# A change to a kernel

A Trainium2 kernel in raw Bass. Each change is traced through the code before it is run; then its result is given, and at the end why.

## The inputs

The reference program's inputs, by name, type and shape:

~~~text
x: float32 [2, 1024, 256]
cond_256: float32 [2, 64]
L0_cond_q_right: float32 [4, 64]
L0_cond_spectral_gate: float32 [1, 1, 1, 64]
L1_cond_Wq: float32 [256, 256]
L1_cond_Wk: float32 [256, 256]
L1_cond_Wv: float32 [256, 256]
L1_cond_Wo: float32 [256, 256]
L1_cond_g1w: float32 [256, 64]
L1_cond_g1b: float32 [256]
L1_cond_b1w: float32 [256, 64]
L1_cond_b1b: float32 [256]
L1_cond_g2w: float32 [256, 64]
L1_cond_g2b: float32 [256]
L1_cond_b2w: float32 [256, 64]
L1_cond_b2b: float32 [256]
L1_cond_gate_w: float32 [1024, 256]
L1_cond_hid_w: float32 [1024, 256]
L1_cond_out_w: float32 [256, 1024]
~~~

## The kernel

This version passes the check below. Parts that the changes do not touch are left out, as marked.

~~~python
import concourse.bass as bass
from concourse import mybir
from contextlib import ExitStack
P = 128
BATCH, SEQ, D = 2, 1024, 256
HEADS, DH = 16, 16
HIDDEN = 1024
QUAT = D // 4
DT = 64
TOK = BATCH * SEQ
NT = TOK // P
CT = 4
CW = CT * P
NCH = NT // CT
BCH = NCH // BATCH
KT = D // P
GH = 4
NG = BATCH * HEADS // GH
LT = SEQ // P
HALF = 512
NHALF = SEQ // HALF
QT = HALF // P
VW = DH + 1
Q_PARTS = (0, 0, 1)
K_PARTS = (0, 1, 0)
PROD_ROWS = DH * len(K_PARTS)
ALL_ROWS = PROD_ROWS + 2
ROWS = 64
PAIRS = GH // 2
# ... lines 30 to 36 stand in the diff
DIRECT = 2
COEFS = 39
QEPS, NEPS = 1e-8, 1e-6
def build(nc, xt, cond, coef, wt, gwt, ft, out):
# ... lines 41 to 43 left out
    with ctx:
        def sb(name, shape, dt, scope=None):
            return (scope or ctx).enter_context(nc.sbuf_tensor(name, shape, dt))
        def sem(name):
            return ctx.enter_context(nc.semaphore(name))
        ident = sb("ident", [P, P], f32)
        x1 = sb("x1", [P, NT, D], f32)
        attn = sb("attn", [P, NT, D], f32)
        wo_hi, wo_lo = (sb(f"wo_{s}", [P, KT, D], f32r) for s in ("hi", "lo"))
        gb = sb("gb", [P, BATCH, 8], f32)
        sumsq = sb("sumsq", [P, 2, NT], f32)
        ms = sb("ms", [P, 2, NT], f32)
        inv_rms = sb("inv_rms", [P, 2, NT], f32)
        neg_half = sb("neg_half", [P, CT], f32)
        squares = sb("squares", [P, 2, D], bf16)
# ... lines 59 to 61 left out
        o_raw = sb("o_raw", [P, CT, GH, VW], f32)
# ... lines 63 to 88 left out
        prob = [sb(f"prob{i}", [P, HALF], f32, scope_b) for i in range(PR)]
        ot = sb("ot", [P, HALF], f32, scope_b)
# ... lines 91 to 95 left out
        at_hi = sb("at_hi", [P, KT, CW], f32r, scope_b)
        at_lo = sb("at_lo", [P, KT, CW], f32r, scope_b)
        xs2 = sb("xs2", [P, CT, D], f32, scope_b)
        yn_f = sb("yn_f", [P, KT, CW], f32, scope_b)
        yn_hi = [sb(f"yn_hi{i}", [P, KT, CW], f32r, scope_b) for i in range(BCH)]
        yn_lo = [sb(f"yn_lo{i}", [P, KT, CW], f32r, scope_b) for i in range(BCH)]
# ... lines 102 to 108 left out
        psum = ctx.enter_context(nc.psum_tensor("psum", [P, 8, 512], f32))
        scr_qk = nc.dram_tensor("scr_qk", (2, 2, D, TOK), f32, kind="Internal").ap()
        scr_max = nc.dram_tensor("scr_max", (NG * NHALF, 2, GH * QT, P), f32, kind="Internal").ap()
        plan, bank_total = {}, [0] * 8
        before = {}
# ... lines 114 to 119 left out
        NSTEP = NG * NHALF * LT
        UNITS = NG * GH * LT
        GU = GH * LT
        HU = GH * QT
        T_AT = 2
        def unit(u):
            half, pair, t, e = u % GU // HU, u % HU // (2 * QT), u % (2 * QT) // 2, u % 2
            return u // GU, e, pair, half * QT + t
# ... lines 128 to 144 stand in the diff
        def side_items(step):
# ... lines 146 to 153 stand in the diff
            return items
        last_output = ("O", NG * NHALF - 1)
        max_no = {}
        for item in [("max", u) for u in range(HU + LEAD)] + [i for step in range(NSTEP) for i in max_items(step)]:
# ... lines 158 to 166 stand in the diff
        early = [("W", 0), ("L0", 0), ("SC", 0), ("L0", 1), ("xs_T", 0), ("SC", 1), ("L0", 2),
                 ("QK", 0, 0), ("QK", 0, 1), ("xs_T", 1), ("W", 1), ("SC", 2)]
        early += [("SEL", w, pair, 0) for pair in range(PAIRS) for w in (1, 0)]
        early += [("QK", 1, 0), ("QK", 1, 1), ("V", 0, 0), ("V", 0, 1)]
        early += [("SEL", w, pair, 1) for pair in range(PAIRS) for w in (1, 0)]
        tail = [("L0", 3), ("SC", 3), ("QK", 0, 2), ("QK", 0, 3), ("xs_T", 2), ("V", 1, 0), ("V", 1, 1),
# ... lines 173 to 183 stand in the diff
        def direct(c, j):
            return c < BCH and j < DIRECT
        qk_tiles = [step[1:] for step in prep if step[0] == "QK"]
        qk_no = {tile: i for i, tile in enumerate(qk_tiles)}
        rest_no = {tile: i for i, tile in enumerate(tile for tile in qk_tiles if not direct(*tile))}
# ... lines 189 to 195 left out
        for step in prep:
# ... lines 197 to 218 left out
        for step in fin:
# ... lines 220 to 247 left out
        ms_ready = sem("ms_ready")
        inv_ready = sem("inv_ready")
# ... lines 250 to 259 left out
        max_filled = [sem(f"max_filled{e}") for e in range(2)]
        max_used = sem("max_used")
        ones_loaded = sem("ones_loaded")
        o_cleared = sem("o_cleared")
# ... lines 264 to 269 stand in the diff
        nmax_hi_ready = sem("nmax_hi_ready")
# ... lines 271 to 284 stand in the diff
        h_hi_ready = sem("h_hi_ready")
        h_lo_ready = sem("h_lo_ready")
        h_used = sem("h_used")
        stored = sem("stored")
        def wait_filled(eng, *key):
            eng.wait_ge(tile_filled, plan[key][0] + 1)
        def wait_evacuated(eng, *key):
            eng.wait_ge(evacuated[plan[key][1]], plan[key][2])
        def wait_bank(eng, *key):
            if before[key]:
                eng.wait_ge(evacuated[plan[key][1]], before[key])
        def bank_of(*key):
            return psum[:, plan[key][1], :]
        def free_sem(*key):
            return evacuated[plan[key][1]]
        def max_slot(item):
# ... lines 301 to 307 stand in the diff
            return gb[:, b, i:i + 1]
        def wait_h_used(eng, n):
            c, ht = ffn_units[n]
            if ht == HT - 1:
                wait_filled(eng, "out", c, CT - 1)
            else:
                eng.wait_ge(h_used, c * (HT - 1) + ht + 1)
        def wait_item(eng, *item):
            eng.wait_ge(max_used, max_no[item] + 1)
# ... lines 317 to 324 stand in the diff
            r, i = n // 2, n % 2
            if r < 4:
# ... lines 327 to 337 stand in the diff
        def wait_preparation(eng):
            wait_filled(eng, *last_use[NCH - 1][1])
            eng.wait_ge(parts_ready, len(rest_no))
            for j in range(4):
                wait_saved(eng, j, NCH - 1)
                wait_saved(eng, j, NCH - 2)
        block = ctx.enter_context(nc.Block())
        @block.sync
        def _(sp):
# ... lines 347 to 370 left out
            def load_stack(g):
                b, hg = g // (NG // BATCH), g % (NG // BATCH)
                if g >= SLOTS:
                    sp.wait_ge(pv_done, (g - SLOTS + 1) * NHALF * LT)
                for j in (hg // 2 * 2, hg // 2 * 2 + 1):
                    for c in range(BCH):
                        wait_saved(sp, j, b * BCH + c)
                ch, tok = slice(hg * GH * DH, (hg + 1) * GH * DH), slice(b * SEQ, (b + 1) * SEQ)
                for w, (stack, parts) in enumerate(((q_st, Q_PARTS), (k_st, K_PARTS))):
                    for i, part in enumerate(parts):
                        src = scr_qk[w, part, ch, tok].rearrange("(p e d) t -> e d p t", e=2, d=DH)
                        for e in range(2):
                            row = ROWS * e + DH * i
                            sp.dma_start(stack[g % SLOTS][row:row + DH, :, :].bitcast(f32), src[e]
                                         ).then_inc(stack_loaded[g % SLOTS], 16)
            def load_max(n):
# ... lines 387 to 390 left out
                src = scr_max[n].rearrange("a (e p t) l -> e a p (t l)", e=2, p=PAIRS)
# ... lines 392 to 395 left out
            for step in prep:
                what, rest = step[0], step[1:]
                if what == "L0" and rest[0] + 2 < NCH:
                    wait_filled(sp, "L0", rest[0], 1)
                    load_x(rest[0] + 2)
                elif what == "QK":
                    save_parts(*rest)
                    if rest == (1, 1):
                        load_stack(1)
                elif step == ("item", ("pair", 0, 1)):
# ... lines 406 to 412 stand in the diff
                load_max(NHALF * g - 1)
                load_max(NHALF * g)
            load_max(NHALF * NG - 1)
            def store(c, first, last):
                for tt in range(first, last):
                    wait_evacuated(sp, "out", c, tt)
                rows = slice((c % BCH) * CW + first * P, (c % BCH) * CW + last * P)
                sp.dma_start(out[c // BCH, rows, :].rearrange("(t p) d -> p t d", p=P),
                             attn[:, c * CT + first:c * CT + last, :]).then_inc(stored, 16)
# ... lines 422 to 425 left out
            sp.wait_ge(stored, 16 * (NCH - 1 + CT))
        @block.gpsimd
        def _(pool):
# ... lines 429 to 438 left out
            nc.gpsimd.memset(v_sb[:, :, :, DH:VW], 1.0).then_inc(consts_ready, 1)
            def low_weights(i):
                pool.wait_ge(w_hi_ready, i + 1)
                hi, lo = (w_hi[:, i, :, :], w_lo[:, i, :, :]) if i < 3 else (wo_hi[:, :, :], wo_lo[:, :, :])
                nc.gpsimd.tensor_tensor(lo, w_raw[:, i, :, :], hi.bitcast(f32), ALU.subtract).then_inc(w_lo_ready, 1)
            def low_part(c):
                for kt in range(KT):
                    pool.wait_ge(xn_hi_ready, KT * c + kt + 1)
                    nc.gpsimd.tensor_tensor(xn_lo[c % 2][:, kt, :], xf[:, kt, :],
                                            xn_hi[c % 2][:, kt, :].bitcast(f32), ALU.subtract
                                            ).then_inc(xn_lo_ready, 1)
            def inverse_root(norm, c):
                pool.wait_ge(ms_ready, NCH * norm + c + 1)
                t = slice(c * CT, (c + 1) * CT)
                nc.gpsimd.tensor_tensor(inv_rms[:, norm, t], ms[:, norm, t], neg_half[:, :], ALU.pow
                                        ).then_inc(inv_ready, 1)
            def add_residuals(c):
# ... lines 456 to 462 stand in the diff
                wait_e_used(pool, "T", n)
                if n:
                    pool.wait_ge(nmax_saved, 16 * n)
                nc.gpsimd.tensor_copy(nmax_t[:, 0, :], nmax_raw[:, :]).then_inc(nmax_hi_ready, 1)
                pool.wait_ge(nmax_hi_ready, n + 1)
                nc.gpsimd.tensor_tensor(nmax_t[:, 1, :], nmax_raw[:, :], nmax_t[:, 0, :].bitcast(f32),
                                        ALU.subtract).then_inc(nmax_split, 1)
# ... lines 470 to 486 left out
            def normalise(n):
# ... lines 488 to 494 left out
                ).then_inc(o_normed, 1)
            wait_preparation(pool)
            for step in range(NSTEP):
                if step in fw_steps:
# ... lines 499 to 502 left out
                    nc.gpsimd.tensor_tensor(fw_dst(n, 1), f_raw[:, n % 2, :], fw_dst(n, 0).bitcast(f32), ALU.subtract
                                            ).then_inc(fw_ready, 1)
                for item in side_items(step):
                    if item[0] == "O":
# ... lines 507 to 541 stand in the diff
                elif step[0] == "SC":
                    inverse_root(1, step[1])
                elif step[0] == "WO" and step[2] == 1:
                    c = step[1]
                    for pair in range(2):
                        wait_evacuated(pool, "WO", c, pair)
                    add_residuals(c)
                elif step[0] == "y_T":
                    low_part2(step[1], step[2])
                elif step[0] == "F" and 1 <= step[1] <= len(ffn_units):
                    n = step[1] - 1
                    pool.wait_ge(h_hi_ready, n + 1)
                    nc.gpsimd.tensor_tensor(h_lo[n % 3][:, :], h_f[n % 2][:, :], h_hi[n % 3][:, :].bitcast(f32),
                                            ALU.subtract).then_inc(h_lo_ready, 1)
        @block.scalar
        def _(act):
# ... lines 558 to 560 left out
            def sum_squares(norm, t, src):
                n = norm * NT + t
                if n >= 2:
                    act.wait_ge(squares_done, n - 1)
                nc.scalar.activation(squares[:, n % 2, :], src, ACT.Square, accum_out=sumsq[:, norm, t:t + 1]
                                     ).then_inc(squares_done, 1)
            def square_tokens(c):
                for pair in range(2):
                    wait_filled(act, "L0", c, pair)
                    for i in range(2):
                        sum_squares(0, c * CT + 2 * pair + i, bank_of("L0", c, pair)[:, i * D:(i + 1) * D])
            def norm_affine(norm, c, kt):
# ... lines 573 to 582 stand in the diff
                nc.scalar.activation((yn_f if norm else xf)[:, kt, :], bank_of(*key), ACT.Identity,
                                     scale=gb_col(b, norm, 0, kt), bias=gb_col(b, norm, 1, kt)
                                     ).then_inc(free_sem(*key), 1)
            def part1(c, j):
                n = rest_no.get((c, j))
                wait_filled(act, "QK", c, j)
                if c >= (2 if j < DIRECT else 1):
                    wait_saved(act, j, c - (2 if j < DIRECT else 1))
                scale = 1.0 if j % 2 else DH ** -0.5
                nc.scalar.activation(qk_parts[part_buffer(c, j)][:, 0, :], bank_of("QK", c, j), ACT.Copy, scale=scale
                                     ).then_inc(part1_ready, 1)
                if n is not None:
                    if n >= 3:
                        act.wait_ge(parts_ready, n - 2)
                    nc.scalar.activation(qk_rest[n % 3][:, :], bank_of("QK", c, j), ACT.Copy, scale=scale
                                         ).then_inc(free_sem("QK", c, j), 1)
            def copy_maxima(n, src):
                if n:
                    act.wait_ge(nmax_split, n)
                return nc.scalar.activation(nmax_raw[:, :], src[0:HU, 0:P], ACT.Copy)
            for step in prep:
# ... lines 604 to 616 left out
                elif what == "SC" and rest[0] >= DVE_CHUNKS:
# ... lines 618 to 622 left out
                    for i in range(CT):
                        n = c * CT + i
                        last = nc.scalar.activation(xs[c % 2][:, i, :], x1[:, n, :], ACT.Copy,
                                                    scale=inv_rms[:, 0, n:n + 1])
# ... lines 627 to 647 left out
                                         ACT.Copy).then_inc(free_sem("V", c, pair), 1)
                elif step == ("item", ("T", 0)):
                    wait_filled(act, "T", 0)
                    copy_maxima(0, bank_of("T", 0)).then_inc(free_sem("T", 0), 1)
            def copy_outputs(n, src):
                if n:
                    act.wait_ge(o_normed, n)
                o = src.rearrange("p (t h d) -> p t h d", t=CT, h=GH)
                return nc.scalar.activation(o_raw[:, :, :, :], o[:, :, :, 0:VW], ACT.Copy)
            def copy_o_bank(o, part):
                cols = slice(part * (HALF // 2), (part + 1) * (HALF // 2))
                if part:
                    act.wait_ge(pv_done, LT * (o + 1))
                else:
                    act.wait_ge(o_half_done, o + 1)
                    if o:
                        act.wait_ge(side_filled, side_no["O", o - 1] + 1)
                nc.scalar.activation(ot[:, cols], O_BANK[:, cols], ACT.Copy).then_inc(o_copied, 1)
# ... lines 666 to 715 stand in the diff
                        act.wait_ge(fw_ready, 2 * r)
                    act.dma_start(f_raw[:, :, :].rearrange("p a n -> p (a n)"), ft[:, r, :]).then_inc(f_loaded, 16)
            def high_hidden(n):
                wait_evacuated(act, "hid", n)
                if n >= 3:
                    wait_h_used(act, n - 3)
                nc.scalar.activation(h_hi[n % 3][:, :], h_f[n % 2][:, :], ACT.Copy).then_inc(h_hi_ready, 1)
            for step in fin:
                what, rest = step[0], step[1:]
                if what == "O":
                    wait_filled(act, *step)
                    copy_outputs(rest[0], bank_of(*step)).then_inc(free_sem(*step), 1)
                elif what == "a_T":
                    c, kt = rest
                    wait_filled(act, "a_T", c, kt)
                    nc.scalar.activation(at_hi[:, kt, :], bank_of("a_T", c, kt), ACT.Copy).then_inc(at_hi_ready, 1)
# ... lines 732 to 749 left out
        def _(dve):
# ... lines 751 to 781 left out
            for k, (a, b, op) in enumerate(((1, 2, ALU.add), (3, 2, ALU.subtract), (1, 3, ALU.subtract),
                                            (2, 1, ALU.subtract))):
                last = nc.vector.tensor_tensor(tmp[:, :, k:k + 1], r(a), r(b), op)
# ... lines 785 to 800 left out
            for b in range(BATCH):
# ... lines 802 to 804 left out
                last = nc.vector.tensor_tensor(gb[:, b, :], gb[:, b, :], qc[:, 7:15], ALU.add)
            last.then_inc(gb_ready, 1)
            def mean_squares(norm, c):
                t = slice(c * CT, (c + 1) * CT)
                nc.vector.tensor_scalar(ms[:, norm, t], sumsq[:, norm, t], 1.0 / D, NEPS, ALU.mult, ALU.add
                                        ).then_inc(ms_ready, 1)
            def scale_tokens(norm, c, src, dst, ready):
                dve.wait_ge(inv_ready, NCH * norm + c + 1)
                for i in range(CT):
                    n = c * CT + i
                    last = nc.vector.tensor_scalar(dst[:, i, :], src[:, n, :], inv_rms[:, norm, n:n + 1], None,
                                                   ALU.mult)
                last.then_inc(ready, 1)
            def copy_tokens(c):
                for pair in range(2):
                    t = c * CT + 2 * pair
                    dve.wait_ge(squares_done, t + 2)
                    nc.vector.tensor_copy(x1[:, t:t + 2, :], bank_of("L0", c, pair).rearrange("p (t d) -> p t d", t=2)
                                          ).then_inc(free_sem("L0", c, pair), 1)
            def item_of_max_slot(item):
                what, n = item[0], item[1]
                slot = max_slot(item)
                dve.wait_ge(max_filled[unit(item[1])[1]], item[1] // 2 + 1)
                if what == "max":
                    b, (_, e, pair, t) = n // HU % 2, unit(n)
# ... lines 830 to 835 stand in the diff
                    dve.wait_ge(o_normed, n)
                nc.vector.reciprocal(rsum[:, :, :, :], o_raw[:, :, :, DH:VW]).then_inc(rsum_ready, 1)
            for step in prep:
                what, rest = step[0], step[1:]
                if what == "L0" and rest[0] < NCH - 1:
                    copy_tokens(rest[0])
                elif what == "SC":
# ... lines 843 to 845 left out
                    dve.wait_ge(squares_done, CT * (c + 1))
                    mean_squares(0, c)
                    if c < DVE_CHUNKS:
                        for pair in range(2):
                            wait_evacuated(dve, "L0", c, pair)
# ... lines 851 to 862 left out
                elif what == "QK" and direct(*rest):
# ... lines 864 to 866 left out
                    nc.vector.scalar_tensor_tensor(out=parts[:, 1, :], in0=bank_of("QK", c, j),
                                                   scalar=1.0 if j % 2 else DH ** -0.5,
                                                   in1=parts[:, 0, :].bitcast(f32), op0=ALU.mult, op1=ALU.subtract
                                                   ).then_inc(free_sem("QK", c, j), 1)
                elif what == "SEL" and rest[0] == 1:
                    _, pair, c = rest
                    wait_filled(dve, *step)
                    nc.vector.tensor_scalar(k_st[0][:, pair, c * CW:(c + 1) * CW], bank_of(*step), ones_col[:, 0:1], None,
                                            ALU.add).then_inc(free_sem(*step), 1)
# ... lines 876 to 880 left out
            nc.vector.memset(O_BANK, 0.0).then_inc(o_cleared, 1)
            for s in range(NSTEP):
                for i, item in enumerate(max_items(s)):
# ... lines 884 to 891 stand in the diff
                    reciprocal_sums(rest[0])
# ... lines 893 to 899 stand in the diff
                if what == "WO":
                    c, pair = rest
                    t = c * CT + 2 * pair
                    wait_filled(dve, "WO", c, pair)
                    nc.vector.tensor_tensor(attn[:, t:t + 2, :], bank_of("WO", c, pair).rearrange("p (t d) -> p t d", t=2),
                                            x1[:, t:t + 2, :], ALU.add).then_inc(free_sem("WO", c, pair), 1)
                    continue
                if what == "SC":
                    c = rest[0]
                    dve.wait_ge(squares_done, NT + CT * (c + 1))
# ... lines 910 to 912 left out
                if what == "y_T":
                    c, kt = rest
                    wait_evacuated(dve, "y_T", c, kt)
# ... lines 916 to 933 left out
        def _(pe):
# ... lines 935 to 952 left out
            def split_product(dst, stationary, moving, first=True, last=True):
                passes = [(s, m) for (sh, sl), (mh, ml) in zip(stationary, moving)
                          for s, m in ((sl, mh), (sh, ml), (sh, mh))]
                for i, (s, m) in enumerate(passes):
                    ins = nc.tensor.matmul(dst, s, m, start=first and i == 0, stop=last and i == len(passes) - 1)
# ... lines 958 to 981 left out
            def do_pair(*units):
                items = [("max", u) for u in units]
# ... lines 984 to 1003 left out
            def transpose_maxima(n, dst):
                wait_item(pe, "max", HU * n + HU - 1)
                return nc.tensor.transpose(dst[0:HU, 0:P], nmax[:, n % 2, :, :, :].rearrange("p e a t -> p (e a t)"),
                                           ident[:, :])
            def transpose_outputs(n, dst):
                pe.wait_ge(o_copied, 2 * (n + 1))
                return blocks(dst, [ot[:, t * P:(t + 1) * P] for t in range(CT)])
# ... lines 1011 to 1019 stand in the diff
                elif what == "O":
                    last = transpose_outputs(n, dst)
# ... lines 1022 to 1028 stand in the diff
                    last = blocks(dst, y_blocks(item[2]))
                last.then_inc(side_filled, 1)
            def scores(s, i):
                g, half, kt = s // (NHALF * LT), s // LT % NHALF, s % LT
# ... lines 1033 to 1051 stand in the diff
                        pe.wait_ge(o_cleared, 1)
                if kt == LT - 1 and part == 1:
                    pe.wait_ge(o_copied, 2 * (s // LT) + 1)
# ... lines 1055 to 1063 stand in the diff
            for step in prep:
                what, rest = step[0], step[1:]
                if what == "L0":
                    c = rest[0]
# ... lines 1068 to 1070 left out
                    for pair in range(2):
                        wait_bank(pe, "L0", c, pair)
# ... lines 1073 to 1075 left out
                                last = nc.tensor.matmul(bank_of("L0", c, pair)[:, i * D:(i + 1) * D],
                                                        x_t[c % 2][:, kt, t * P:(t + 1) * P], rot[:, kt, :],
                                                        start=kt == 0, stop=kt == KT - 1)
# ... lines 1079 to 1084 left out
                elif what == "QK":
# ... lines 1086 to 1090 left out
                    cols = slice((j // 2) * P, (j // 2 + 1) * P)
# ... lines 1092 to 1115 left out
                elif step == ("item", ("T", 0)):
                    wait_bank(pe, "T", 0)
                    transpose_maxima(0, bank_of("T", 0)).then_inc(tile_filled, 1)
# ... lines 1119 to 1123 left out
            pe.wait_ge(w_lo_ready, 4)
            for s in range(NSTEP + 1):
                items = max_items(s) if s < NSTEP else []
                pair = len(items) >= 2 and items[0][0] == items[-1][0] == "max"
# ... lines 1128 to 1133 stand in the diff
                    if pair:
                        max_around(items[0], s, (2, 3))
                    else:
                        for i in (2, 3):
                            scores(s, i)
                for item in side_items(s) if s < NSTEP else []:
                    do_side(item)
                if s >= 1:
                    values(s - 1, 1)
                if s + 1 < NSTEP:
                    if pair:
                        max_around(items[-1], s + 1, (0, 1))
# ... lines 1146 to 1152 stand in the diff
                    transposes(("a_T", *rest), attn_blocks(*rest))
                    continue
                if what == "WO":
                    c, pair = rest
                    for kt in range(KT):
                        wait_evacuated(pe, "a_T", c, kt)
                    wait_bank(pe, "WO", c, pair)
                    project_out(bank_of("WO", c, pair), pair).then_inc(tile_filled, 1)
                    continue
                if what == "y_T":
                    c, kt = rest
                    pe.wait_ge(ys_ready, c + 1)
# ... lines 1165 to 1169 left out
                if what != "F":
                    continue
                n = rest[0]
                if n == OUT_LAG:
                    pe.wait_ge(max_used, len(max_no))
# ... lines 1175 to 1184 stand in the diff
                        split_product(bank_of(name, n),
                                      [(fw_hi[:, w, kt, cols], fw_lo[:, w, kt, cols]) for kt in range(KT)],
                                      [(yn_hi[c][:, kt, :], yn_lo[c][:, kt, :]) for kt in range(KT)]
                                      ).then_inc(tile_filled, 1)
                if n >= OUT_LAG:
                    m = n - OUT_LAG
                    c, ht = ffn_units[m]
                    pe.wait_ge(h_lo_ready, m + 1)
                    for tt in range(CT):
# ... lines 1194 to 1196 left out
                        ins = split_product(bank_of("out", c, tt)[:, 0:D], [(h_hi[m % 3][:, t], h_lo[m % 3][:, t])],
                                            [(fo_hi[:, ht, :], fo_lo[:, ht, :])], ht == 0, ht == HT - 1)
                        if ht == HT - 1:
                            ins.then_inc(tile_filled, 1)
                    if ht < HT - 1:
                        ins.then_inc(h_used, 1)
def layouts(x, q_right, gate, wq, wk, wv, wo, norm_w, norm_b, cond, gate_w, hid_w, out_w):
    import numpy as _np
    def turned(w):
        rows, cols = w.shape
# ... lines 1207 to 1224 left out
def kernel(**inputs):
# ... lines 1226 to 1237 left out
    for name, value in laid.items():
        arrays[f"in_{name}"] = _np.ascontiguousarray(value)
        args.append(nc.dram_tensor(f"in_{name}", value.shape, _mybir.dt.from_np(value.dtype), kind="ExternalInput").ap())
    args.append(nc.dram_tensor("out_x", (BATCH, SEQ, D), _mybir.dt.float32, kind="ExternalOutput").ap())
# ... lines 1242 to 1244 left out
~~~

## The check

Each version is built for the chip and then run in the instruction-level simulator with its race detector on. The run must end, and the outputs must be finite and agree with the reference within bounds. A version can fail by a data race, a semaphore race, a deadlock, NaN or inf, wrong values, a read of memory that it has not written, or a refusal by the build. The simulator fills memory that was never written with NaN and refuses most reads of bytes that still belong to an earlier tile.

## Change 1, to the kernel above

~~~diff
--- before.py
+++ after.py
@@ -30,7 +30,7 @@
 SLOTS = 3
 EB = 3
 PR = 8
-LEAD = 12
+LEAD = 10
 HT = HIDDEN // P
 DVE_CHUNKS = 3
 DVE_NORMS = 2
@@ -128,17 +128,14 @@
         def head_rows(e, n):
             return slice(ROWS * e, ROWS * e + n)
         HEAD_ORDER = ((0, 0), (0, 1), (1, 0), (1, 1))
-        half_done = NSTEP // BATCH
-        placed = {half_done + d: item for d, item in (
-            (-4, ("a_T", 0, 0)), (-3, ("a_T", 0, 1)), (-1, ("WO", 0, 0)), (2, ("WO", 0, 1)),
-            (5, ("a_T", 1, 0)), (7, ("a_T", 1, 1)), (10, ("WO", 1, 0)), (13, ("WO", 1, 1)),
-            (15, ("y_T", 0, 0)), (18, ("y_T", 0, 1)), (23, ("y_T", 1, 0)), (26, ("y_T", 1, 1)))}
+        WIDE = (UNITS - HU - LEAD) // 2 + 2
+        EW = EB + 4
+        placed = {WIDE: [("a_T", 0, 0), ("a_T", 0, 1)], WIDE + 1: [("WO", 0, 0)], WIDE + 2: [("WO", 0, 1)],
+                  WIDE + 3: [("a_T", 1, 0), ("a_T", 1, 1)], WIDE + 4: [("WO", 1, 0)],
+                  WIDE + 5: [("y_T", 0, 0), ("y_T", 0, 1)], WIDE + 6: [("WO", 1, 1)],
+                  WIDE + 8: [("y_T", 1, 0)], WIDE + 9: [("y_T", 1, 1)]}
         fw_loads = {8 * r + 4: r for r in range(6)}
         fw_steps = {8 * r + 7 + i: 2 * r + i for r in range(6) for i in range(2)}
-        square_steps = {half_done + 1: (0, 0), half_done + 4: (0, 1), half_done + 12: (1, 0), half_done + 15: (1, 1)}
-        mean_steps = {half_done + 6: 0, half_done + 17: 1}
-        cuts = [placed[step] for step in sorted(placed) if placed[step][0] != "WO"]
-        cut_no = {item: i for i, item in enumerate(cuts)}
         def max_items(step):
             first = HU + LEAD + 2 * step
             return [("max", first), ("max", first + 1)] if first < UNITS else []
@@ -146,8 +143,7 @@
             items = []
             if step % LT == 1 and step > LT:
                 items.append(("O", step // LT - 1))
-            if step in placed:
-                items.append(placed[step])
+            items += placed.get(step, [])
             first = HU + LEAD + 2 * step
             if first % HU == T_AT and first // HU - 1 < NG * NHALF:
                 items.append(("T", first // HU - 1))
@@ -158,9 +154,11 @@
             max_no[item] = len(max_no)
         e_no = {("S", 0, 0): 0, ("S", 0, 1): 1}
         for step in range(NSTEP):
-            for item in ([("S", step, 2), ("S", step, 3)] + side_items(step)
-                         + [("S", step + 1, i) for i in range(2) if step + 1 < NSTEP]):
+            for item in ([("S", step, i) for i in (2, 3) if step <= WIDE] + side_items(step)
+                         + [("S", step + 1, i) for i in range(2 if step < WIDE else GH) if step + 1 < NSTEP]):
                 e_no[item] = len(e_no)
+        wide_no = e_no["S", WIDE, 2]
+        by_vector = [n for item, n in e_no.items() if n >= wide_no and item[0] != "S"]
         side_no = {}
         for item in [i for step in range(NSTEP) for i in side_items(step)]:
             side_no[item] = len(side_no)
@@ -173,11 +171,12 @@
                 ("QK", 1, 2), ("QK", 1, 3), ("xs_T", 3)] + qkv(2) + qkv(3)
         pending = [("pair", u, u + 1) for u in range(0, HU + LEAD, 2)]
         pending.insert((HU + T_AT) // 2, ("T", 0))
-        alone = [("SC", 3), ("QK", 1, 2), ("xs_T", 2), ("xs_T", 3)]
+        paired = {("L0", 3), ("QK", 0, 2), ("QK", 0, 3), ("V", 1, 0), ("QK", 1, 2), ("xs_T", 3)}
+        paired |= {(w, c, j) for c in range(2, NCH) for w, j in (("QK", 1), ("QK", 3), ("V", 1))}
         prep = early + [("switch",), ("item", pending.pop(0))]
         for what in tail:
             prep.append(what)
-            if pending and what not in alone:
+            if what in paired:
                 prep.append(("item", pending.pop(0)))
                 if prep[-1][1][0] == "T":
                     prep.append(("item", pending.pop(0)))
@@ -264,6 +263,7 @@
         scores_filled = [sem(f"scores_filled{e}") for e in range(2)]
         side_filled = sem("side_filled")
         e_used = sem("e_used")
+        v_used = sem("v_used")
         pv_done = sem("pv_done")
         o_copied = sem("o_copied")
         o_half_done = sem("o_half_done")
@@ -271,14 +271,11 @@
         nmax_split = sem("nmax_split")
         rsum_ready = sem("rsum_ready")
         o_normed = sem("o_normed")
-        wo_added = sem("wo_added")
         at_hi_ready = sem("at_hi_ready")
         squares_done = sem("squares_done")
         x12_ready = sem("x12_ready")
         ys_ready = sem("ys_ready")
         yn_hi_ready = sem("yn_hi_ready")
-        cut_hi_ready = sem("cut_hi_ready")
-        cut_ready = sem("cut_ready")
         fw_hi_ready = sem("fw_hi_ready")
         fw_ready = sem("fw_ready")
         yn_lo_ready = sem("yn_lo_ready")
@@ -301,7 +298,11 @@
             s = 2 * (max_no[item] % 2)
             return psum[:, s:s + 2, :]
         def e_bank(*item):
-            return psum[:, 4 + e_no[item] % EB, :]
+            n = e_no[item]
+            if n < wide_no:
+                return psum[:, 4 + n % EB, :]
+            k = (n - wide_no) % EW
+            return psum[:, k if k < 4 else 4 + (wide_no + k - 4) % EB, :]
         O_BANK = psum[:, 7, :]
         def gb_col(b, norm, off, kt):
             i = 4 * norm + 2 * off + kt
@@ -317,8 +318,12 @@
         def wait_e_used(eng, *item):
             if item in (("T", 0), last_output):
                 wait_evacuated(eng, *item)
+            elif e_no[item] in by_vector:
+                eng.wait_ge(v_used, by_vector.index(e_no[item]) + 1)
             else:
-                eng.wait_ge(e_used, e_no[item] + 1)
+                eng.wait_ge(e_used, scalar_tiles(e_no[item] + 1))
+        def scalar_tiles(n):
+            return n - sum(v < n for v in by_vector)
         def last_o_of(c):
             return NHALF * (NG // BATCH * (c // BCH + 1) - 1) + c % BCH
         def fw_dst(n, part):
@@ -327,11 +332,6 @@
                 return (fw_hi, fw_lo)[part][:, r // 2, r % 2, i * 512:i * 512 + 512]
             ht = 4 * (r - 4) + 2 * i
             return (fo_hi, fo_lo)[part][:, ht:ht + 2, :].rearrange("p a d -> p (a d)")
-        def wait_cut(eng, *item):
-            eng.wait_ge(cut_ready, cut_no[item] + 1)
-        def cut_dst(item, part):
-            hi_lo = (at_hi, at_lo) if item[0] == "a_T" else (yn_hi[item[1]], yn_lo[item[1]])
-            return hi_lo[part][:, item[2], :]
         def wait_saved(eng, j, c):
             count = c // 2 + 1 if j < DIRECT else c + 1
             eng.wait_ge(parts_saved[part_buffer(c, j)], 16 * count)
@@ -406,7 +406,7 @@
                     copy_ones()
                 elif step == ("item", ("T", 0)):
                     load_max(0)
-                    load_stack(2)
+            load_stack(2)
             for g in range(1, NG):
                 if SLOTS <= g + 1 < NG:
                     load_stack(g + 1)
@@ -456,7 +456,7 @@
                 t = slice(c * CT, (c + 1) * CT)
                 nc.gpsimd.tensor_tensor(x1[:, t, :], x1[:, t, :], attn[:, t, :], ALU.add).then_inc(x12_ready, 1)
             def low_part2(c, kt):
-                pool.wait_ge(yn_hi_ready, KT * (c - BCH) + kt + 1)
+                pool.wait_ge(yn_hi_ready, KT * c + kt + 1)
                 nc.gpsimd.tensor_tensor(yn_lo[c][:, kt, :], yn_f[:, kt, :], yn_hi[c][:, kt, :].bitcast(f32),
                                         ALU.subtract).then_inc(yn_lo_ready, 1)
             def split_maxima(n):
@@ -507,35 +507,12 @@
                         normalise(item[1])
                     elif item[0] == "T":
                         split_maxima(item[1])
-                    elif item[0] == "WO":
+                    elif item[0] == "WO" and item[2] == 1:
                         wait_e_used(pool, *item)
-                        t = item[1] * CT + 2 * item[2]
-                        nc.gpsimd.tensor_tensor(attn[:, t:t + 2, :], attn[:, t:t + 2, :], x1[:, t:t + 2, :], ALU.add
-                                                ).then_inc(wo_added, 1)
-                if step in mean_steps:
-                    c = mean_steps[step]
-                    pool.wait_ge(squares_done, NT + CT * (c + 1))
-                    nc.gpsimd.tensor_scalar(ms[:, 1, c * CT:(c + 1) * CT], sumsq[:, 1, c * CT:(c + 1) * CT],
-                                            1.0 / D, NEPS, ALU.mult, ALU.add).then_inc(ms_ready, 1)
-                    inverse_root(1, c)
-                    pool.wait_ge(inv_ready, NCH + c + 1)
-                    t = slice(c * CT, (c + 1) * CT)
-                    if c:
-                        wait_e_used(pool, "y_T", c - 1, 1)
-                    nc.gpsimd.tensor_tensor(xs2[:, :, :], attn[:, t, :],
-                                            inv_rms[:, 1, t].unsqueeze(2).to_broadcast([P, CT, D]), ALU.mult
-                                            ).then_inc(ys_ready, 1)
-                    pool.wait_ge(ys_ready, c + 1)
-                    add_residuals(c)
-                    pool.wait_ge(x12_ready, c + 1)
-                item = placed.get(step)
-                if item in cut_no:
-                    n = cut_no[item]
-                    wait_e_used(pool, *item)
-                    nc.gpsimd.tensor_copy(cut_dst(item, 0), yn_f[:, n % 2, :]).then_inc(cut_hi_ready, 1)
-                    pool.wait_ge(cut_hi_ready, n + 1)
-                    nc.gpsimd.tensor_tensor(cut_dst(item, 1), yn_f[:, n % 2, :], cut_dst(item, 0).bitcast(f32),
-                                            ALU.subtract).then_inc(cut_ready, 1)
+                        inverse_root(1, item[1])
+                        add_residuals(item[1])
+                    elif item[0] == "y_T":
+                        low_part2(item[1], item[2])
             for step in fin:
                 if step == last_output:
                     normalise(step[1])
@@ -573,10 +550,8 @@
                 b = c // BCH
                 key = ("y_T" if norm else "xs_T", c, kt)
                 act.wait_ge(gb_ready, 1)
-                if norm and c == BCH:
-                    act.wait_ge(cut_ready, len(cuts))
-                elif norm:
-                    act.wait_ge(yn_lo_ready, KT * (c - BCH - 1) + kt + 1)
+                if norm:
+                    act.wait_ge(yn_lo_ready, KT * (c - 1) + kt + 1)
                 elif c:
                     act.wait_ge(xn_lo_ready, KT * (c - 1) + kt + 1)
                 wait_filled(act, *key)
@@ -666,50 +641,24 @@
             def side_item(item):
                 act.wait_ge(side_filled, side_no[item] + 1)
                 src = e_bank(*item)
-                if item[0] == "T":
-                    ins = copy_maxima(item[1], src)
-                elif item[0] == "O":
-                    ins = copy_outputs(item[1], src)
-                elif item[0] == "WO":
-                    t = item[1] * CT + 2 * item[2]
-                    ins = nc.scalar.activation(attn[:, t:t + 2, :], src.rearrange("p (t d) -> p t d", t=2), ACT.Copy)
-                else:
-                    i = cut_no[item]
-                    if i == 0:
-                        wait_preparation(act)
-                    if i >= 2:
-                        wait_cut(act, *cuts[i - 2])
-                    if item[0] == "y_T":
-                        ins = nc.scalar.activation(yn_f[:, i % 2, :], src, ACT.Identity,
-                                                   scale=gb_col(item[1] // BCH, 1, 0, item[2]),
-                                                   bias=gb_col(item[1] // BCH, 1, 1, item[2]))
-                    else:
-                        ins = nc.scalar.activation(yn_f[:, i % 2, :], src, ACT.Copy)
+                ins = copy_maxima(item[1], src) if item[0] == "T" else copy_outputs(item[1], src)
                 ins.then_inc(e_used, 1)
             wait_filled(act, *last_use[NCH - 1][1])
             act.wait_ge(w_lo_ready, 4)
             for s in range(NSTEP + 1):
-                if s == NSTEP:
-                    copy_o_bank(s // LT - 1, 0)
-                else:
-                    for h in range(GH):
-                        if s and s % LT == 0 and h == PAIRS:
-                            copy_o_bank(s // LT - 1, 0)
-                        e, pair = HEAD_ORDER[h]
-                        act.wait_ge(scores_filled[e], PAIRS * s + pair + 1)
-                        if s >= PR // GH and h == 0:
-                            act.wait_ge(pv_done, s - PR // GH + 1)
-                        nc.scalar.activation(prob[(GH * s + h) % PR][:, :], e_bank("S", s, h), ACT.Exp
-                                             ).then_inc(e_used, 1)
-                if s and s % LT == 0:
+                for h in range(GH if s < NSTEP else 0):
+                    if s and s % LT == 0 and h == PAIRS and s < WIDE:
+                        copy_o_bank(s // LT - 1, 0)
+                    e, pair = HEAD_ORDER[h]
+                    act.wait_ge(scores_filled[e], PAIRS * s + pair + 1)
+                    if s >= PR // GH and h == 0:
+                        act.wait_ge(pv_done, s - PR // GH + 1)
+                    nc.scalar.activation(prob[(GH * s + h) % PR][:, :], e_bank("S", s, h), ACT.Exp
+                                         ).then_inc(e_used, 1)
+                if s and s % LT == 0 and s < WIDE:
                     copy_o_bank(s // LT - 1, 1)
-                for item in side_items(s) if s < NSTEP else []:
+                for item in side_items(s) if s < WIDE else []:
                     side_item(item)
-                if s in square_steps:
-                    c, pair = square_steps[s]
-                    act.wait_ge(wo_added, 2 * c + pair + 1)
-                    for i in range(2):
-                        sum_squares(1, c * CT + 2 * pair + i, attn[:, c * CT + 2 * pair + i, :])
                 if s in fw_loads:
                     r = fw_loads[s]
                     if r:
@@ -830,6 +779,48 @@
                     t %= QT
                     nc.vector.tensor_reduce(out=nmax[:, b, e, pair, t:t + 1], in_=slot, axis=AX.XY, op=ALU.max,
                                             negate=True).then_inc(max_used, 1)
+            def late_item(item):
+                what, c = item[0], item[1]
+                dve.wait_ge(side_filled, side_no[item] + 1)
+                src = e_bank(*item)
+                if what == "O":
+                    dve.wait_ge(o_normed, c)
+                    o = src.rearrange("p (t h d) -> p t h d", t=CT, h=GH)
+                    nc.vector.tensor_copy(o_raw[:, :, :, :], o[:, :, :, 0:VW]).then_inc(v_used, 1)
+                    reciprocal_sums(c)
+                elif what == "a_T":
+                    kt = item[2]
+                    nc.vector.tensor_copy(at_hi[:, kt, :], src).then_inc(at_hi_ready, 1)
+                    dve.wait_ge(at_hi_ready, KT * c + kt + 1)
+                    nc.vector.tensor_tensor(at_lo[:, kt, :], src, at_hi[:, kt, :].bitcast(f32), ALU.subtract
+                                            ).then_inc(v_used, 1)
+                elif what == "WO":
+                    t = c * CT + 2 * item[2]
+                    nc.vector.tensor_tensor(attn[:, t:t + 2, :], src.rearrange("p (t d) -> p t d", t=2),
+                                            x1[:, t:t + 2, :], ALU.add).then_inc(v_used, 1)
+                    wait_e_used(dve, *item)
+                    for i in range(2):
+                        n = NT + t + i
+                        dve.wait_ge(squares_done, n - 1)
+                        nc.vector.scalar_tensor_tensor(out=squares[:, n % 2, :], in0=attn[:, t + i, :], scalar=1.0,
+                                                       in1=attn[:, t + i, :], op0=ALU.mult, op1=ALU.mult,
+                                                       accum_out=sumsq[:, 1, t + i:t + i + 1]).then_inc(squares_done, 1)
+                    if item[2] == 1:
+                        dve.wait_ge(squares_done, NT + CT * (c + 1))
+                        mean_squares(1, c)
+                        scale_tokens(1, c, attn, xs2, ys_ready)
+                else:
+                    kt = item[2]
+                    if c:
+                        dve.wait_ge(yn_lo_ready, KT * (c - 1) + kt + 1)
+                    nc.vector.tensor_scalar(yn_f[:, kt, :], src, gb_col(c // BCH, 1, 0, kt), gb_col(c // BCH, 1, 1, kt),
+                                            ALU.mult, ALU.add).then_inc(v_used, 1)
+                    wait_e_used(dve, *item)
+                    nc.vector.tensor_copy(yn_hi[c][:, kt, :], yn_f[:, kt, :]).then_inc(yn_hi_ready, 1)
+            def copy_o_bank_late(o):
+                dve.wait_ge(pv_done, LT * (o + 1))
+                dve.wait_ge(side_filled, side_no["O", o - 1] + 1)
+                nc.vector.tensor_copy(ot[:, :], O_BANK).then_inc(o_copied, 2)
             def reciprocal_sums(n):
                 wait_e_used(dve, "O", n)
                 if n:
@@ -884,8 +875,16 @@
                     if i == 1 and s % LT == 2 and s > LT:
                         reciprocal_sums(s // LT - 1)
                     item_of_max_slot(item)
-                if s % LT == 2 and s > LT and len(max_items(s)) < 2:
+                if s % LT == 2 and s > LT and len(max_items(s)) < 2 and s < WIDE:
                     reciprocal_sums(s // LT - 1)
+                if s == WIDE:
+                    wait_preparation(dve)
+                if s >= WIDE:
+                    if s % LT == 0:
+                        copy_o_bank_late(s // LT - 1)
+                    for item in side_items(s):
+                        late_item(item)
+            copy_o_bank_late(NSTEP // LT - 1)
             for step in fin:
                 what, rest = step[0], step[1:]
                 if what == "O":
@@ -893,7 +892,7 @@
                     continue
                 if what == "a_T":
                     c, kt = rest
-                    dve.wait_ge(at_hi_ready, KT * (c - BCH) + kt + 1)
+                    dve.wait_ge(at_hi_ready, KT * c + kt + 1)
                     nc.vector.tensor_tensor(at_lo[:, kt, :], bank_of("a_T", c, kt), at_hi[:, kt, :].bitcast(f32),
                                             ALU.subtract).then_inc(free_sem("a_T", c, kt), 1)
                     continue
@@ -1011,9 +1010,20 @@
             def attn_blocks(c, kt):
                 pe.wait_ge(o_normed, last_o_of(c) + 1)
                 return a_blocks(c, kt)
+            def wait_e_bank(n):
+                if n < wide_no:
+                    if n >= EB:
+                        pe.wait_ge(e_used, n - EB + 1)
+                    return
+                if n < wide_no + 4:
+                    pe.wait_ge(max_used, len(max_no))
+                pe.wait_ge(e_used, scalar_tiles(n - EW + 1))
+                behind = sum(v <= n - EW for v in by_vector)
+                if behind:
+                    pe.wait_ge(v_used, behind)
             def do_side(item):
                 what, n = item[0], item[1]
-                pe.wait_ge(e_used, e_no[item] - EB + 1)
+                wait_e_bank(e_no[item])
                 dst = e_bank(*item)
                 if what == "T":
                     last = transpose_maxima(n, dst)
@@ -1022,7 +1032,7 @@
                 elif what == "a_T":
                     last = blocks(dst, attn_blocks(n, item[2]))
                 elif what == "WO":
-                    wait_cut(pe, "a_T", n, 1)
+                    wait_e_used(pe, "a_T", n, 1)
                     last = project_out(dst, item[2])
                 else:
                     pe.wait_ge(ys_ready, n + 1)
@@ -1033,19 +1043,18 @@
                 n = e_no["S", s, i]
                 e, pair = HEAD_ORDER[i]
                 rows = head_rows(e, ALL_ROWS)
-                if n >= EB:
-                    pe.wait_ge(e_used, n - EB + 1)
+                wait_e_bank(n)
                 if s % LT == 0 and i == 0:
                     pe.wait_ge(max_loaded[NHALF * (g % SLOTS) + half], 16 * 2 * (g // SLOTS + 1))
                 nc.tensor.matmul(e_bank("S", s, i), k_st[g % SLOTS][rows, pair, kt * P:(kt + 1) * P],
                                  q_st[g % SLOTS][rows, pair, half * HALF:(half + 1) * HALF],
                                  start=True, stop=True).then_inc(scores_filled[e], 1)
-            def values(s, part):
+            def values(s, part=None):
                 g, kt = s // (NHALF * LT), s % LT
                 b, hg = g // (NG // BATCH), g % (NG // BATCH)
-                cols = slice(part * (HALF // 2), (part + 1) * (HALF // 2))
-                pe.wait_ge(e_used, e_no["S", s, 3] + 1)
-                if kt == 0 and part == 0:
+                cols = slice(0, HALF) if part is None else slice(part * (HALF // 2), (part + 1) * (HALF // 2))
+                wait_e_used(pe, "S", s, 3)
+                if kt == 0 and part != 1:
                     if s:
                         pe.wait_ge(o_copied, 2 * (s // LT))
                     else:
@@ -1055,9 +1064,9 @@
                 for i, (e, pair) in enumerate(HEAD_ORDER):
                     h = 2 * pair + e
                     last = nc.tensor.matmul(O_BANK[32 * h:32 * h + VW, cols], v_sb[:, b * LT + kt, hg * GH + h, :],
-                                            prob[(GH * s + i) % PR][:, cols], start=kt == 0 and part == 0,
+                                            prob[(GH * s + i) % PR][:, cols], start=kt == 0 and part != 1,
                                             stop=kt == LT - 1, skip_group_check=True)
-                if part == 1:
+                if part != 0:
                     last.then_inc(pv_done, 1)
                 elif kt == LT - 1:
                     last.then_inc(o_half_done, 1)
@@ -1128,6 +1137,18 @@
                 if s == 0:
                     for i in range(2):
                         scores(s, i)
+                if s >= WIDE:
+                    if s == WIDE:
+                        for i in (2, 3):
+                            scores(s, i)
+                    values(s - 1)
+                    if s < NSTEP:
+                        for item in side_items(s):
+                            do_side(item)
+                    if s + 1 < NSTEP:
+                        for i in (0, 2, 1, 3):
+                            scores(s + 1, i)
+                    continue
                 if s >= 1:
                     values(s - 1, 0)
                 if s < NSTEP:
@@ -1146,7 +1167,8 @@
                     else:
                         for i in (0, 1):
                             scores(s + 1, i)
-            pe.wait_ge(e_used, len(e_no))
+            pe.wait_ge(e_used, scalar_tiles(len(e_no)))
+            pe.wait_ge(v_used, len(by_vector))
             for step in fin:
                 what, rest = step[0], step[1:]
                 if what == "a_T":
@@ -1175,10 +1197,9 @@
                 if n < len(ffn_units):
                     c, ht = ffn_units[n]
                     if n == 0:
-                        pe.wait_ge(cut_ready, len(cuts))
                         pe.wait_ge(fw_ready, len(fw_steps))
-                    if ht == 0 and c >= BCH:
-                        pe.wait_ge(yn_lo_ready, KT * (c - BCH + 1))
+                    if ht == 0:
+                        pe.wait_ge(yn_lo_ready, KT * (c + 1))
                     cols = slice(ht * P, (ht + 1) * P)
                     for w, name in enumerate(("gate", "hid")):
                         wait_bank(pe, name, n)
~~~

### Trace

1. The hunks in order.
- `LEAD` 12 to 10.
- `placed` becomes lists from `WIDE`; `EW` is new; `square_steps`, `mean_steps` and `cuts` go.
- `side_items` adds lists. `e_no` is reordered, with `wide_no` and `by_vector`. `paired` replaces `alone`.
- Semaphore `v_used` is added; `wo_added`, `cut_hi_ready` and `cut_ready` go.
- `e_bank` uses banks 0-6 from `wide_no`. `wait_e_used` and `scalar_tiles` follow it.
- SP moves `load_stack(2)` after the prep loop.
- Pool loses the squares, means, scaling and cut work; it gets `inverse_root`, `add_residuals` and `low_part2`.
- Act drops late side items and late O copies.
- DVE gains `late_item` and `copy_o_bank_late`.
- PE gains `wait_e_bank`, whole-width `values` and the wide loop. Fin counts lose `- BCH`.

2. Constants. NG=8, NSTEP=128, UNITS=256, HU=16. `max_items` starts at 26+2s, so the last pair is s=114 (254, 255). WIDE=(256-26)//2+2=117, EW=7. Late items: 117 a_T00, a_T01; 118 WO00; 119 WO01; 120 a_T10, a_T11; 121 O14, WO10; 122 y_T00, y_T01; 123 WO11; 125 y_T10; 126 y_T11. T items fall at s=4 mod 8: T1 at 4, T15 at 116, before WIDE. Step 124 gives 16, which is filtered out.

3. Does the prep list consume `pending` exactly? It has 13 pairs plus T0 at index 9, so 14 entries. One is popped at the start. `paired` has 6+6=12 names, and the one that meets T0 pops twice: 1+12+1=14. T0 comes after pair (16,17), so units 0-15 precede it. The body of `qkv` is left out; with the named tiles in it, no pop finds the list empty and nothing is lost.

4. `load_stack(2)`: slot 2 is fresh, the waits are for j=2,3 and c=0,1, and all `save_parts` are already issued. Act's `part1` waits for the previous save before overwriting a buffer, so the count 16*(c+1) cannot be reached by a later save. Stack 2 is first needed from unit 64, step 19. It cannot block earlier work.

5. Bank numbering. At step 117 PE issues S117,2; S117,3; a_T00; a_T01; then S118 0,2,1,3. `e_no` has the same tiles with S118 as 0,1,2,3. Does the swap break counts? Heads 0,1 use `scores_filled[0]` and 2,3 use `[1]`, each still ascending, and each tile's bank comes from its own number. It does not.
Tiles wide_no..+3 take banks 0-3 after `max_used` reaches 256. Tile wide_no+4 takes bank 4+wide_no%3, last held by wide_no-3, which is n-7. The wait `scalar_tiles(n - EW + 1)` covers exactly that tile; tiles +5 and +6 likewise. Later reuse is every 7 tiles, and `behind` covers DVE tiles up to n-7. Each late item makes one `v_used` increment in list order, so indices match.

6. O bank. Act copies o=0..13, the last at s=112, leaving `o_copied` at 28. DVE at s=120 waits `pv_done` 120, given by `values(119)`, which PE issues first in its step 120, and `side_filled` past O13. It adds 2, giving 30. PE's `values(120)` wants 2*15=30, and O14 wants 30. The last copy waits 128 and O14, giving 32 for fin's O15. In `values` with `part` None, start=True at kt=0 covers all 512 columns; at 117 kt=4 it accumulates into bits set in both halves. PE ordered Act's 28 before DVE's addition, so the mixed producers are ordered.
The increment is 2 on a compute instruction. The Trainium skill's constraint list gives compute semaphores an increment of 1. No printed check of the builder refuses 2, so a small doubt stays.

7. Is there a cycle in the wide loop? Numbering from WO00=0: S119 1-4, WO01 5, S120 6-9, a_T10 10, a_T11 11, S121 12-15, O14 16, WO10 17, S122 18-21, y_T00 22, y_T01 23. `values(120)` needs DVE's s=120 copy, behind WO01's scaling, which needs Pool's `inverse_root(1,0)`. Pool needs `v_used` of WO01 and `ms_ready` 5, both issued by DVE before its `inv_ready` wait. y_T01 needs tile 16, O14: DVE waits `o_normed` 14, from `normalise(13)`, whose reciprocal is at DVE s=114. All edges point backwards.

8. a_T and WO buffers. DVE writes `at_hi`, waits `at_hi_ready`, subtracts into `at_lo`, then increments `v_used`; PE's WO waits for a_T(n,1). a_T10 overwrites `at_hi` after `side_filled`, given by PE after WO01; the Trainium skill states that matmuls complete in program order. The WO add has one PSUM input and overwrites `attn` after PE read it in a_T. `wait_preparation(dve)` precedes the first write to the shared scope. Fin's Act writes come after PE has waited `v_used` for all.

9. Squares. WO00 has n=16,17, waiting 15 and 16. DVE waited for 16 in prep's SC 3, so Act's increments cannot mix. WO11 ends with a wait for 24 before `mean_squares`. Fin's Act begins at n=24 wanting 23, behind PE's DVE-dependent tiles; DVE's fin WO evacuation sits after its wait for 24. Was `sumsq` written under the name read? `accum_out` targets `sumsq[:, 1, t+i]`, the same cells. The `accum_out` behaviour of `scalar_tensor_tensor` is not printed; a sum is the plain reading.

10. Pool and y_T. `add_residuals` writes `x1` after `v_used` of WO(c,1), so DVE's `x1` read is over; DVE and Pool then both only read `attn`. `xs2` is rewritten at WO11, after DVE's y_T01 waited `side_filled`, so PE has read it. `yn_f[:, kt]` for c=1 waits `yn_lo_ready` 1 and 2; fin c=2 waits 3 and 4, supplied by `low_part2(1, ...)`. `yn_hi_ready` counts KT*c+kt+1 agree. `gb` was written by DVE long before, with own-completion waits such as `at_hi_ready` in between.

11. `o_raw` for O14: DVE waits `o_normed` 14, increments `v_used`, and `reciprocal_sums` waits on it. Act writes O15 after `o_normed` 15. The O13 path still uses `e_used` and the reciprocal at s=114; the `s < WIDE` guard drops only s=122, replaced inside `late_item`. No second reciprocal occurs.

12. Weighing. No race, cycle or miscount follows from the printed lines. The riskiest new access is the reuse of max banks 0-3 by score tiles from step 117, closed by `pe.wait_ge(max_used, len(max_no))`. Remaining doubt lies with `then_inc(o_copied, 2)`, `accum_out` on the vector instruction and the omitted fin lines. The forecast is a pass.

Verdict before the run: it passes the check (chance of passing: 77 in 100).

### Result

The version passed the check.

## Why change 1 passed

A near version failed with a data race:

~~~text
RaceCondition: Single-core race (core 0)
WRITE(xs2) without proper synchronization with prior op READ(xs2) which is PE instruction #2369, but this WRITE is only synchronized with PE instructions through #2368.
Prior Instruction I-6999 :  PE Matmult wait:S[ys_ready]>=1 out=[dt.float32@psum_set+1536:[[4096, 128], [1, 128]]] in=[dt.float32@ident_set:[[128, 128], [1, 128]], dt.float32@xs2_set:[[1024, 128], [1, 128]]] start_tensor_calc=True stop_tensor_calc=True is_transpose=True tile_size=(128, 128) tile_position=(0, 0) 
[cut]
~~~

From that version to this one:

~~~diff
--- before.py
+++ after.py
@@ -133,5 +133,5 @@
         placed = {WIDE: [("a_T", 0, 0), ("a_T", 0, 1)], WIDE + 1: [("WO", 0, 0)], WIDE + 2: [("WO", 0, 1)],
                   WIDE + 3: [("a_T", 1, 0), ("a_T", 1, 1)], WIDE + 4: [("WO", 1, 0)],
-                  WIDE + 5: [("WO", 1, 1), ("y_T", 0, 0)], WIDE + 6: [("y_T", 0, 1)],
+                  WIDE + 5: [("y_T", 0, 0), ("y_T", 0, 1)], WIDE + 6: [("WO", 1, 1)],
                   WIDE + 8: [("y_T", 1, 0)], WIDE + 9: [("y_T", 1, 1)]}
         fw_loads = {8 * r + 4: r for r in range(6)}
~~~

The place most likely to break is the single buffer `xs2`. In `late_item`, `("WO", c, 1)` ends with `scale_tokens(1, c, attn, xs2, ys_ready)`, and that path has no wait of its own for PE's earlier reads of `xs2`.

The order in `placed` supplies it: `WIDE + 5: [("y_T", 0, 0), ("y_T", 0, 1)], WIDE + 6: [("WO", 1, 1)]`. DVE waits `side_filled` for both y_T tiles of chunk 0 before it reaches WO11. Both transposes of the old data are then complete when `xs2` is rewritten.

The near version put `("WO", 1, 1)` ahead of `("y_T", 0, 0)`. After WO11's `side_filled`, DVE could rewrite `xs2` while PE still had y_T00 and y_T01 to read.

The message fits: the PE read waits `ys_ready` >= 1 and writes at `+1536`, which is bank 3. Counted from `wide_no`, y_T00 there is tile 31, and 31 % 7 = 3. The write is synchronized only through #2368, likely WO11's last matmul. The message does not name the writer; WO11's `scale_tokens` is the likely one.

The deciding rule comes from code and message: a buffer that one engine reads may be rewritten by another only after a wait that covers that engine's last read.

The trace in hindsight. The forecast was right. Step 10 decided it: "`xs2` is rewritten at WO11, after DVE's y_T01 waited `side_filled`". Step 12 ranks the max banks as the riskiest access, though the near run failed at `xs2`. The recount finds one false item, in step 1: Pool did not lose the squares. They were Act's, in the removed `if s in square_steps:` block with `sum_squares(1, ...)`, and Pool already called `inverse_root` and `add_residuals` in its removed mean step. The slip does not touch the argument, since step 9 places the new squares on DVE correctly. Step 3 rested on the left-out body of `qkv`, and step 9 leaned on left-out fin lines, which step 12 names as open. The pass settles, for the builder and simulator, the doubts about `then_inc(o_copied, 2)` in step 6 and `accum_out` in step 9; it shows nothing about the chip.

To carry over. When a schedule table reorders work across engines around a single-buffered tile, check that the writer's engine has already waited on the completion of the last reader at the point where the new order puts the rewrite.
